# A change to a kernel

A Trainium2 kernel in raw Bass. Each change is traced through the code before it is run; then its result is given, and at the end why.

## The inputs

The reference program's inputs, by name, type and shape:

~~~text
x: float32 [3125, 256]
src: int32 [103125]
dst: int32 [103125]
edge_attr_8: float32 [103125, 8]
edge_weight: float32 [103125]
L0_gnn_Wq: float32 [256, 256]
L0_gnn_Wk: float32 [256, 256]
L0_gnn_Wv: float32 [256, 256]
L0_gnn_Wo: float32 [256, 256]
L0_ffn_router_w1: float32 [256, 128]
L0_ffn_router_b1: float32 [128]
L0_ffn_router_w2: float32 [128, 6]
L0_ffn_router_b2: float32 [6]
L0_ffn_expert_w1: float32 [6, 256, 256]
L0_ffn_expert_b1: float32 [6, 256]
L0_ffn_expert_w2: float32 [6, 256, 256]
L0_ffn_expert_b2: float32 [6, 256]
L0_ffn_expert_w3: float32 [6, 256, 256]
L0_ffn_expert_b3: float32 [6, 256]
L1_gnn_weight: float32 [256, 256]
L1_gnn_attn_l: float32 [4, 64]
L1_gnn_attn_r: float32 [4, 64]
L1_ffn_Wr: float32 [256, 8]
L1_ffn_br: float32 [8]
L1_ffn_W1: float32 [8, 256, 256]
L1_ffn_b1: float32 [8, 256]
L1_ffn_g1: float32 [8, 256]
L1_ffn_be1: float32 [8, 256]
L1_ffn_m1: float32 [8, 256]
L1_ffn_v1: float32 [8, 256]
L1_ffn_W2: float32 [8, 256, 256]
L1_ffn_b2: float32 [8, 256]
L1_ffn_g2: float32 [8, 256]
L1_ffn_be2: float32 [8, 256]
L1_ffn_m2: float32 [8, 256]
L1_ffn_v2: float32 [8, 256]
L1_ffn_Wo: float32 [8, 256, 256]
L1_ffn_bo: float32 [8, 256]
L2_gnn_W: float32 [2, 128, 256]
L2_gnn_b: float32 [2, 128]
L2_gnn_a: float32 [2, 256]
L2_ffn_weight: float32 [256, 256]
L2_ffn_bias: float32 [256]
L3_gnn_W: float32 [256, 256]
L3_gnn_b: float32 [256]
L3_ffn_gamma: float32 [256]
L3_ffn_beta: float32 [256]
L3_ffn_Wr: float32 [256, 8]
L3_ffn_br: float32 [8]
L3_ffn_W1: float32 [8, 256, 512]
L3_ffn_b1: float32 [8, 512]
L3_ffn_W2: float32 [8, 512, 256]
L3_ffn_b2: float32 [8, 256]
~~~

## The kernel

This version passes the check below. Parts that the changes do not touch are left out, as marked.

~~~python
import concourse.bass as bass
from concourse import mybir
from contextlib import ExitStack
fp32 = mybir.dt.float32
i32 = mybir.dt.int32
bf16 = mybir.dt.bfloat16
ALU = mybir.AluOpType
ACT = mybir.ActivationFunctionType
AX = mybir.AxisListType
P = 128
N = 3125
F = 256
# ... lines 13 to 22 left out
    def sb(self, name, shape, dt=fp32):
        return self.ctx.enter_context(self.nc.sbuf_tensor(f"{self.name}_{name}", shape, dt))
# ... lines 25 to 38 left out
def projection_phase(nc, name, ident_dram, a_dram, w_drams, out_drams, res_dram=None, bias_dram=None,
# ... lines 40 to 44 left out
    with ExitStack() as ctx:
        s = Scope(nc, ctx, name)
        ident = s.sb("ident", [P, P])
# ... lines 48 to 81 left out
        with nc.Block() as block:
            @block.sync
            def _(sp):
# ... lines 85 to 88 left out
                sp.dma_start(ident[:], ident_dram).then_inc(const_loaded, 16)
# ... lines 90 to 130 left out
            def _(pe):
                def turn(g):
# ... lines 133 to 135 left out
                    for t in range(GROUP):
                        for k in range(2):
                            c = (t * 2 + k) * P
                            last = nc.tensor.transpose(tp[:, c:c + P], xn[g % 2][:, t, k * P:(k + 1) * P], ident[:])
# ... lines 140 to 162 left out
            def _(dve):
                def fold():
                    at = nout
                    for v, (_, heads) in zip(dotv, dots):
                        for of in [w[:, k, :] for k in range(2)] + ([bias] if bias is not None else []):
                            dve.tensor_tensor(prod[:], of[:, 0:F], v[:], ALU.mult)
                            dve.drain()
                            dve.tensor_reduce(of[:, at:at + heads], prod[:].rearrange("p (h d) -> p h d", h=heads),
                                              AX.X, ALU.add)
# ... lines 172 to 231 left out
MIX = 4
def moe_phase(nc, name, ident_dram, left, right, x_dram, mixed_dram, out_dram, router, gate, w1, hidden_act, w2, w3, b3,
# ... lines 234 to 238 left out
    halves = [(0, 3), (3, GROUP)]
    routed = len(router) == 4
    with ExitStack() as ctx:
        s = Scope(nc, ctx, name)
        ident = s.sb("ident", [P, P])
# ... lines 244 to 266 left out
        score = s.sb("score", [P, TILES, MIX])
# ... lines 268 to 282 left out
        before = s.sb("before", [P, Ex, Ex])
# ... lines 284 to 290 left out
        total = s.sb("total", [P, TILES])
        if gate != "softmax":
            sel = s.sb("sel", [P, TILES, Ex])
            over = s.sb("over", [P, TILES, Ex, Ex])
# ... lines 295 to 338 left out
        loads = [(ident[:], ident_dram)]
# ... lines 340 to 356 left out
        feature_loads = [(to[:], of) for to, of in by_feature]
        with nc.Block() as block:
            @block.sync
            def _(sp):
                sp.dma_start(x2[0][:], rows(x_dram, 0, GROUP * P)).then_inc(row_loaded[0], 16)
                for to, of in loads:
                    sp.dma_start(to, of, allow_slow_non_contiguous=True).then_inc(const_loaded, 16)
                for to, of in feature_loads:
                    sp.dma_start(to, of, allow_slow_non_contiguous=True).then_inc(features_loaded, 16)
                sp.dma_start(x2[1][:], rows(x_dram, 1, GROUP * P)).then_inc(row_loaded[1], 16)
                for g in range(GROUPS):
                    sp.wait_ge(x_mixed, g + 1)
                    sp.dma_start(rows(mixed_dram, g, GROUP * P), x2[g % 2][:]).then_inc(mixed_stored, 16)
                    for to, of in weight_loads[g::GROUPS]:
                        sp.dma_start(to, of).then_inc(weights_loaded, 16)
# ... lines 372 to 396 left out
            def _(act):
                act.wait_ge(mix_shifted, 1)
                act.activation(alpha[:], score[:], ACT.Exp).then_inc(mix_ready, 1)
# ... lines 400 to 408 left out
                for g in range(GROUPS):
# ... lines 410 to 420 left out
                    if routed:
                        for i, (t0, t1) in enumerate(halves):
# ... lines 423 to 425 left out
                for i in range(exps):
                    act.wait_ge(shifted, i + 1)
                    act.activation(ex[:], z2[:], ACT.Exp).then_inc(exp_ready, 1)
                act.wait_ge(features_loaded, 16 * len(feature_loads))
                with act.Fori(0, GROUPS) as g:
                    j = 0
                    for e in range(Ex):
                        for layer, m_n in enumerate(sizes):
                            to = (h1, h2)[layer]
                            for t0, t1 in halves:
# ... lines 436 to 443 left out
            def _(pe):
                pe.wait_ge(const_loaded, 16 * len(loads))
                for g in range(GROUPS):
                    pe.wait_ge(xn_ready, norms * g + norms)
                    pe.wait_ge(xT_ready, g + 1)
                    for t in range(GROUP):
                        for k in range(2):
                            c = (t * 2 + k) * P
                            last = nc.tensor.transpose(pC[:, c:c + P], xn[:, t, k * P:(k + 1) * P], ident[:])
                    last.then_inc(turned, 1)
                    pe.wait_ge(xT_ready, g + 2)
                    if routed:
                        for i, (t0, t1) in enumerate(halves):
# ... lines 457 to 471 left out
                with pe.Fori(0, GROUPS) as g:
                    pe.wait_ge(hidden_ready, HID * g + 1)
                    j = 0
                    for e in range(Ex):
                        done = {}
                        for layer, m_n in enumerate(sizes):
                            w = (wa, wb)[layer]
                            for h, (t0, t1) in enumerate(halves):
# ... lines 480 to 492 left out
                        if e == 0:
                            pe.wait_ge(gates_ready, g + 1)
                            pe.wait_ge(combined, OUT * g + 1)
                            for t in range(GROUP):
                                last = nc.tensor.transpose(pC[0:Ex, t * P:(t + 1) * P], gates[:, t, :], ident[:])
# ... lines 498 to 516 left out
            def _(dve):
                def by_tile(v):
                    return v.rearrange("p (t a) -> p t a", a=1).to_broadcast([P, TILES, MIX])
                dve.tensor_tensor(score[:], left[:, :, F:F + MIX], right[:, :, F + MIX:F + 2 * MIX], ALU.add)
                dve.drain()
                dve.scalar_tensor_tensor(score[:], score[:], 0.01, score[:], ALU.mult, ALU.max)
                dve.drain()
                dve.tensor_reduce(mix_top[:], score[:], AX.X, ALU.max)
                dve.drain()
                dve.tensor_tensor(score[:], score[:], by_tile(mix_top[:]), ALU.subtract).then_inc(mix_shifted, 1)
# ... lines 527 to 547 left out
                dve.tensor_reduce(mix_top[:], alpha[:], AX.X, ALU.add)
# ... lines 549 to 553 left out
                def mix(g):
# ... lines 555 to 560 left out
                    dve.tensor_reduce(mean[:], mixed[:].rearrange("p t (h d) -> p t d h", h=MIX), AX.X, ALU.add)
# ... lines 562 to 567 left out
                for g in range(GROUPS):
                    mix(g)
                    dve.wait_ge(turned, g + 1)
                    for i in range(norms):
                        of = x2[g % 2] if i == 0 else xn
                        for t in range(GROUP):
                            dve.bn_stats(stats[:, t, :], of[:, t, :])
# ... lines 575 to 581 left out
                        for t in range(GROUP):
                            last = dve.tensor_scalar(xn[:, t, :], of[:, t, :], mv[:, t, 0:1], rstd[:, t:t + 1],
# ... lines 584 to 599 left out
                for i in range(exps):
                    if i == exps - 1 and gate != "softmax":
# ... lines 602 to 604 left out
                        dve.tensor_tensor(over[:], zj, ze, ALU.is_gt)
# ... lines 606 to 610 left out
                        dve.tensor_tensor(over[:], over[:], same[:], ALU.add)
                        dve.drain()
                        dve.tensor_reduce(sel[:], over[:], AX.X, ALU.add)
                        dve.drain()
                        dve.tensor_scalar(sel[:], sel[:], 1.5, None, ALU.is_lt)
                    dve.tensor_reduce(top[:], z[:], AX.X, ALU.max)
# ... lines 617 to 622 left out
                    dve.tensor_reduce(total[:], ex[:], AX.X, ALU.add)
                    dve.drain()
                    dve.reciprocal(total[:], total[:])
                    dve.drain()
                    dve.tensor_tensor((all_gates if i == exps - 1 else z)[:], ex[:], wide(total), ALU.mult)
# ... lines 628 to 656 left out
def sparse_moe_phase(nc, name, ident_dram, before_dram, x_dram, out_dram, sorted_dram, router, gate, w1, act_1, b1,
# ... lines 658 to 663 left out
    BLOCKS = TILES + Ex
# ... lines 665 to 667 left out
    with ExitStack() as ctx:
        s = Scope(nc, ctx, name)
        ident = s.sb("ident", [P, P])
# ... lines 671 to 707 left out
        prior = s.sb("prior", [P, Ex, Ex])
# ... lines 709 to 712 left out
        over = s.sb("over", [P, GROUP, Ex, Ex])
# ... lines 714 to 729 left out
        count = s.sb("count", [P, BLOCKS + 1], i32)
# ... lines 731 to 738 left out
        total = s.sb("total", [P, 1], i32)
# ... lines 740 to 803 left out
        consts = [(ident[:], ident_dram), (earlier[:], before_dram), (rb[:], across(router[-1], Ex))]
# ... lines 805 to 826 left out
        def block_total(eng):
            return eng.value_load(total[0:1, 0:1], min_val=1, max_val=BLOCKS)
        with nc.Block() as block:
            @block.sync
            def _(sp):
# ... lines 832 to 845 left out
                for to, of in consts:
                    sp.dma_start(to, of, allow_slow_non_contiguous=True).then_inc(const_loaded, 16)
# ... lines 848 to 851 left out
                for to, of in weights:
                    sp.dma_start(to, of, allow_slow_non_contiguous=True).then_inc(weights_loaded, 16)
# ... lines 854 to 890 left out
            def _(pool):
# ... lines 892 to 895 left out
                pool.iota(count[:], [[1, BLOCKS + 1]], base=0, channel_multiplier=0)
# ... lines 897 to 925 left out
            def _(act):
                act.wait_ge(pool_set, 1)
                act.wait_ge(const_loaded, 16 * len(consts))
                def exponentials(g):
                    for i in range(exps):
                        act.wait_ge(shifted, exps * g + i + 1)
                        act.activation(ex[:], z2[:], ACT.Exp).then_inc(exp_ready, 1)
# ... lines 933 to 965 left out
            def _(pe):
                pe.wait_ge(const_loaded, 16 * len(consts))
                pe.wait_ge(pool_set, 1)
                def turn_group(g):
# ... lines 970 to 972 left out
                    for t in range(GROUP):
                        for k in range(2):
                            c = (t * 2 + k) * P
                            last = nc.tensor.transpose(pX[:, c:c + P], xn[:, g * GROUP + t, k * P:(k + 1) * P], ident[:])
# ... lines 977 to 1036 left out
                def turn():
                    for a in range(2):
                        for k in range(2):
                            c = k * PAIR + a * P
                            last = nc.tensor.transpose(pX[:, c:c + P], xs[:, a, k * P:(k + 1) * P], ident[:])
# ... lines 1042 to 1071 left out
            def _(dve):
# ... lines 1073 to 1076 left out
                def norm(g):
                    dve.wait_ge(x_loaded[g], 16)
                    for i in range(norms):
                        of = x if i == 0 else xn
                        for t in range(GROUP):
                            dve.bn_stats(stats[:, t, :], of[:, g * GROUP + t, 0:F])
# ... lines 1083 to 1089 left out
                        for t in range(GROUP):
                            last = dve.tensor_scalar(xn[:, g * GROUP + t, 0:F], of[:, g * GROUP + t, 0:F], mv[:, t, 0:1],
# ... lines 1092 to 1102 left out
                def choose(g):
# ... lines 1104 to 1108 left out
                    for i in range(exps):
                        dve.tensor_reduce(top[:], z[:], AX.X, ALU.max)
                        dve.drain()
                        dve.tensor_tensor(z2[:], z[:], over_experts(top[:]), ALU.subtract).then_inc(shifted, 1)
                        if i == exps - 1:
                            zj = z[:].rearrange("p t (a e) -> p t a e", a=1).to_broadcast(pairs)
                            ze = z[:].rearrange("p t (e a) -> p t e a", a=1).to_broadcast(pairs)
                            dve.tensor_tensor(over[:], zj, ze, ALU.is_gt)
# ... lines 1117 to 1121 left out
                            dve.tensor_tensor(over[:], over[:], same[:], ALU.add)
                            dve.drain()
                            dve.tensor_reduce(both[:], over[:], AX.X, ALU.add)
# ... lines 1125 to 1131 left out
                        if i < exps - 1:
                            dve.tensor_reduce(top[:], ex[:], AX.X, ALU.add)
# ... lines 1134 to 1140 left out
                    dve.tensor_reduce(share[:, mine, 1], ex[:], AX.X, ALU.add)
# ... lines 1142 to 1150 left out
                    dve.tensor_reduce(xn[:, mine, CHOICE], numbered[:], AX.X, ALU.add)
# ... lines 1152 to 1154 left out
                def put(g):
# ... lines 1156 to 1167 left out
                    dve.tensor_reduce(place[:, :, mine], picked[:, :, mine, :], AX.X, ALU.add)
# ... lines 1169 to 1171 left out
                def plan():
# ... lines 1173 to 1187 left out
                    dve.tensor_copy(total[:], ends[:, Ex - 1:Ex])
# ... lines 1189 to 1193 left out
                    dve.tensor_reduce(expert[:], past[:], AX.X, ALU.add)
# ... lines 1195 to 1197 left out
                    dve.tensor_reduce(used[:], past[:], AX.X, ALU.add)
# ... lines 1199 to 1215 left out
                dve.tensor_copy(countf[:], count[:])
# ... lines 1217 to 1287 left out
def ffn0(nc, a, x, out, by_expert):
    p = "L0_ffn_"
    sparse_moe_phase(nc, "ffn0", a["ident"], a["before"], x, out, by_expert[0:6 * REGION, :],
# ... lines 1291 to 1293 left out
def ffn1(nc, a, left, right, x, mixed, out):
    p = "L1_ffn_"
    moe_phase(nc, "ffn1", a["ident"], left, right, x, mixed, out, (a[p + "Wr"], a[p + "br"]), "softmax", a[p + "W1"],
              [(ACT.Relu, *(a[p + n + str(i)] for n in ("b", "g", "be", "m", "v"))) for i in (1, 2)],
              a[p + "W2"], a[p + "Wo"], a[p + "bo"])
def ffn3(nc, a, x, slab, out, by_expert):
    p = "L3_ffn_"
    sparse_moe_phase(nc, "ffn3", a["ident"], a["before"], x, out, by_expert, (a[p + "Wr"], a[p + "br"]),
                     "top2_softmax", a[p + "W1"], ACT.Gelu, a[p + "b1"], None, None, a[p + "W2"], a[p + "b2"],
                     inner_norm=(a[p + "gamma"], a[p + "beta"]), slab=slab)
R = 8
SETS = 4
LAG = 2
SLOTS = 64
MAIN = SLOTS // R
ALL_TILES = TILES + 3
N_EXTRA, EXTRA_BASE = 0, 1
NODE, START, DEGREE, TARGET = 0, 1, 2, 3
EDGE_ROWS = -(-E // P)
BUCKETS = P
HEADS = 8
HD = F // HEADS
MSG = HEADS * (HD + 1)
STATE = MSG + HEADS
EDGE = 1 + HEADS
BIG = 1e30
SCALE = float(HD) ** 0.5
ALL_BODIES = TILES * MAIN + 2 * SETS + SETS
# ... lines 1322 to 1350 left out
def front_phase(nc, name, a, ends_dram, keys_dram, order_dram, perm, counts, natural, place, main_bodies, edges, kv_dram,
                q_dram):
    with ExitStack() as ctx:
        s = Scope(nc, ctx, name)
        before = s.sb("before", [P, P])
# ... lines 1356 to 1378 left out
        total = s.sb("total", [P, BUCKETS])
# ... lines 1380 to 1389 left out
        ident = s.sb("ident", [P, P])
# ... lines 1391 to 1432 left out
        with nc.Block() as block:
            @block.sync
            def _(sp):
# ... lines 1436 to 1439 left out
                sp.dma_start(ident[:], a["ident"]).then_inc(const_loaded, 16)
# ... lines 1441 to 1517 left out
            def _(pe):
                def turn(g):
# ... lines 1520 to 1522 left out
                    for t in range(GROUP):
                        for k in range(2):
                            c = (t * 2 + k) * P
                            last = nc.tensor.transpose(tp[:, c:c + P], xn[g % 2][:, t, k * P:(k + 1) * P], ident[:])
# ... lines 1527 to 1563 left out
            def _(dve):
# ... lines 1565 to 1602 left out
                for g in range(GROUPS):
# ... lines 1604 to 1609 left out
                    dve.tensor_reduce(within[:, tiles_of(g)], below[:], AX.X, ALU.add)
# ... lines 1611 to 1625 left out
                dve.tensor_tensor_scan(run[:].rearrange("p b k -> p (b k)"), again[:].rearrange("p b k -> p (b k)"),
                                       hot[:].rearrange("p b k -> p (b k)"), 0.0, ALU.mult, ALU.add)
                dve.drain()
                dve.tensor_copy(mine[:].rearrange("p (b a) -> p b a", a=1), run[:, :, TILES - 1:TILES])
                dve.drain().then_inc(mine_ready, 1)
                dve.tensor_copy(record[:, :, START], start[:, 0:TILES])
                dve.tensor_copy(record[:, :, DEGREE], deg[:])
                dve.tensor_copy(natural[:, :, 0], start[:, 0:TILES])
                dve.tensor_copy(natural[:, :, 1], deg[:])
                dve.wait_ge(prefix_ready, 1)
                dve.tensor_copy(total[:], p_count[:, BUCKETS:2 * BUCKETS])
                dve.drain()
                dve.tensor_tensor_scan(offset[:], onesf[:], total[:], 0.0, ALU.mult, ALU.add)
                dve.drain()
                dve.scalar_tensor_tensor(offset[:], offset[:], -1.0, total[:], ALU.add, ALU.subtract)
                dve.drain()
                dve.tensor_tensor(offset[:], offset[:], p_count[:, 0:BUCKETS], ALU.add)
                dve.drain()
                for g in range(GROUPS):
                    of = run[:, :, tiles_of(g)]
                    dve.tensor_tensor(of, of, offset[:].rearrange("p (b a) -> p b a", a=1).to_broadcast([P, BUCKETS, GROUP]),
                                      ALU.add)
                    dve.drain()
                    dve.tensor_tensor(of, of, hot[:, :, tiles_of(g)], ALU.mult)
                    dve.drain()
                    dve.tensor_reduce(rankf[:, tiles_of(g)], of.rearrange("p b k -> p k b"), AX.X, ALU.add)
                    dve.drain()
                    dve.tensor_copy(place[:, tiles_of(g)], rankf[:, tiles_of(g)])
                    dve.drain().then_inc(place_ready, 1)
                for k in range(3):
                    dve.tensor_copy(perm[:, TILES + k, NODE:NODE + 1], node[:, 0:1])
                    dve.tensor_copy(perm[:, TILES + k, START:TARGET], spare[:, k, START:TARGET])
                    dve.tensor_copy(perm[:, TILES + k, TARGET:TARGET + 1], node[:, TILES:TILES + 1])
                measure(3)
                scale(3)
                measure(4)
                dve.wait_ge(perm_loaded, 16)
                dve.tensor_copy(degf[:], perm[:, 0:TILES, DEGREE]).then_inc(degf_ready, 1)
                dve.wait_ge(most_ready, 1)
                dve.memset(workf[:], 1.0)
                dve.drain()
                dve.tensor_scalar(workf[:, 0:TILES], most[:], float(R - 1), float(R), ALU.add, ALU.max)
                dve.drain()
                dve.tensor_scalar(workf[:, TILES:ALL_TILES], workf[:, TILES:ALL_TILES], float(R - 1), None, ALU.add)
                dve.drain()
                dve.tensor_copy(bodies[:], workf[:])
                dve.drain()
                dve.tensor_scalar(bodies[:], bodies[:], R.bit_length() - 1, None, ALU.logical_shift_right)
                dve.drain()
                table = counts[:].rearrange("p (k c) -> p k c", c=2)
                dve.tensor_scalar(main_bodies[:], bodies[:, 0:TILES], float(MAIN), None, ALU.min)
                dve.tensor_scalar(table[:, :, N_EXTRA], bodies[0:1, :], float(MAIN), 0.0, ALU.subtract, ALU.max)
                dve.drain()
                dve.tensor_copy(workf[0:1, :], table[:, :, N_EXTRA])
                dve.drain()
                dve.tensor_tensor_scan(sumf[0:1, :], onesf[0:1, 0:ALL_TILES], workf[0:1, :], 0.0, ALU.mult, ALU.add)
                dve.drain()
                dve.tensor_tensor(sumf[0:1, :], sumf[0:1, :], workf[0:1, :], ALU.subtract)
                dve.drain()
                dve.tensor_copy(table[:, :, EXTRA_BASE], sumf[0:1, :])
                dve.drain().then_inc(done, 1)
                dve.wait_ge(done, 1)
                scale(4)
                for g in range(GROUPS):
                    mark_unused(dve, g)
def attention_phase(nc, name, a, perm, main_bodies, edges, kv_dram, q_dram, state_dram):
    with ExitStack() as ctx:
        s = Scope(nc, ctx, name)
        q = s.sb("q", [P, TILES, F])
        all_got = s.sb("got", [P, SETS, R, 2 * F])
# ... lines 1696 to 1702 stand in the diff
        peak = [out[k][:, MSG:STATE] for k in range(SETS)]
        ident = s.sb("ident", [P, P])
        number = s.sb("number", [P, ALL_BODIES])
        ones = s.sb("ones", [P, TILES])
        ends = s.sb("ends", [P, TILES])
        past = all_got[:].rearrange("p s r f -> p (s r f)")[:, 0:ALL_BODIES * TILES]\
            .rearrange("p (b t) -> p b t", t=TILES)
        tile = s.sb("tile", [P, ALL_BODIES])
        turn = s.sb("turn", [P, ALL_BODIES])
        first = s.sb("first", [P, ALL_BODIES])
        tile_of = s.sb("tile_of", [P, ALL_BODIES], i32)
        piece_of = s.sb("piece_of", [P, ALL_BODIES], i32)
        groups = s.sb("groups", [P, 1], i32)
        p_msg = [s.ps(f"p_msg{k}", [P, 512]) for k in range(SETS)]
        p_both = [s.ps(f"p_both{v}", [P, 512]) for v in range(2)]
        p_q = [p_both[v][:, 0:F] for v in range(2)]
        p_weight = [p_both[v][:, F:F + R * HEADS] for v in range(2)]
        const_loaded = s.sem("const_loaded")
        number_set = s.sem("number_set")
        plan_ready = s.sem("plan_ready")
        q_loaded = s.sem("q_loaded")
        index_ready = s.sem("index_ready")
        gathered = [s.sem(f"gathered{k}") for k in range(SETS)]
        released = [s.sem(f"released{k}") for k in range(SETS)]
        pool_waited = s.sem("pool_waited")
        staged = s.sem("staged")
        shifted = s.sem("shifted")
        weights_ready = s.sem("weights_ready")
        keep_ready = s.sem("keep_ready")
        summed = s.sem("summed")
        out_ready = s.sem("out_ready")
        stored = s.sem("stored")
        all_stored = s.sem("all_stored")
        bias = edges[:].bitcast(fp32).rearrange("p t s c -> p (t s) c")
        source = edges[:].rearrange("p t s c -> p (t s) c")
        def group_count(eng):
            return eng.value_load(groups[0:1, 0:1], min_val=1, max_val=TILES * MAIN // SETS)
        with nc.Block() as block:
            @block.sync
            def _(sp):
                sp.dma_start(ident[:], a["ident"]).then_inc(const_loaded, 16)
                sp.wait_ge(plan_ready, 1)
                with sp.Fori(0, group_count(sp)) as g:
                    for k in range(SETS):
                        b = g * SETS + k
                        t = sp.value_load(tile_of[0:1, bass.ds(b, 1)], min_val=0, max_val=TILES)
                        sp.wait_ge(out_ready, b + (LAG + 1))
                        sp.wait_ge(stored, 16 * b + 16 * SETS)
                        sp.dma_start(state_dram[bass.ds(t * P, P), :], out[k][:]).then_inc(stored, 16)
                sp.wait_ge(stored, group_count(sp) * (16 * SETS) + 16 * SETS)
                sp.sem_inc(all_stored, 1)
            @block.gpsimd
            def _(pool):
                pool.iota(number[:], [[1, ALL_BODIES]], base=0, channel_multiplier=0, allow_small_or_imprecise_dtypes=True)
                pool.drain().then_inc(number_set, 1)
                for k in range(SETS):
                    pool.sem_inc(released[k], 1)
                pool.sem_inc(stored, 16 * SETS)
                pool.sem_inc(summed, LAG)
                pool.sem_inc(keep_ready, 1)
                for k in range(TILES):
                    pool.indirect_dma_start(out=q[:, k, :], out_offset=None, in_=q_dram,
                                            in_offset=rows_at(perm[:, k, NODE:NODE + 1])).then_inc(q_loaded, 16)
                def wait_apart(sem, value):
                    pool.wait_ge(sem, value)
                    pool.sem_inc(pool_waited, 1)
                wait_apart(plan_ready, 1)
                with pool.Fori(0, group_count(pool)) as g:
                    for k in range(SETS):
                        wait_apart(index_ready, g * SETS + (k + 1))
                        wait_apart(released[k], g + 1)
                        for r in range(R):
                            pool.indirect_dma_start(out=got[k][:, r, :], out_offset=None, in_=kv_dram,
                                                    in_offset=rows_at(index[k][:, r:r + 1])).then_inc(gathered[k], 16)
            @block.scalar
            def _(act):
                def piece(b):
                    return act.value_load(piece_of[0:1, bass.ds(b, 1)], min_val=0, max_val=TILES * MAIN - 1)
                def find_index(b, k):
                    at = piece(b)
                    act.activation(index[k][:], source[:, bass.ds(at * R, R), 0], ACT.Copy).then_inc(index_ready, 1)
                def stage(b, v):
                    at = piece(b)
                    act.activation(p_q[v].rearrange("p (a n) -> p a n", a=1), q[:, bass.ds(at // MAIN, 1), :],
                                   ACT.Copy, scale=SCALE)
                    act.activation(prod[v][:, :, :, HD], bias[:, bass.ds(at * R, R), 1:EDGE], ACT.Copy).then_inc(staged, 1)
                act.wait_ge(plan_ready, 1)
                for k in range(SETS):
                    find_index(k, k)
                act.wait_ge(q_loaded, 16 * TILES)
                stage(0, 0)
                with act.Fori(0, group_count(act)) as g:
                    for k in range(SETS):
                        b, v = g * SETS + k, k % 2
                        act.wait_ge(shifted, b + 1)
                        act.activation(p_weight[v], score[v][:, 0:R, :].rearrange("p r h -> p (r h)"),
# ... lines 1799 to 1805 stand in the diff
            def _(pe):
                pe.wait_ge(const_loaded, 16)
                pe.wait_ge(plan_ready, 1)
                with pe.Fori(0, group_count(pe)) as g:
                    for k in range(SETS):
# ... lines 1811 to 1820 stand in the diff
                def over(ap, shape, pattern, **kw):
                    return ap.rearrange(pattern, **kw).to_broadcast(shape)
                def plan():
                    every = [P, ALL_BODIES, TILES]
                    dve.memset(ones[:], 1.0)
                    dve.memset(score[0][:, R, :], -BIG)
                    for k in range(SETS):
# ... lines 1828 to 1834 stand in the diff
                    dve.wait_ge(number_set, 1)
                    dve.tensor_scalar(groups[:], ends[:, TILES - 1:TILES], float(SETS - 1), None, ALU.add)
                    dve.tensor_tensor(past[:], over(number[:], every, "p (b a) -> p b a", a=1),
                                      over(ends[:], every, "p (a t) -> p a t", a=1), ALU.is_ge)
                    dve.drain()
                    dve.tensor_scalar(groups[:], groups[:], SETS.bit_length() - 1, None, ALU.logical_shift_right)
                    dve.tensor_reduce(tile[:], past[:], AX.X, ALU.add)
                    dve.drain()
                    dve.tensor_tensor(past[:], past[:], over(main_bodies[:], every, "p (a t) -> p a t", a=1), ALU.mult)
                    dve.drain()
                    dve.tensor_reduce(turn[:], past[:], AX.X, ALU.add)
                    dve.drain()
                    dve.tensor_tensor(turn[:], number[:], turn[:], ALU.subtract)
                    dve.drain()
                    dve.tensor_scalar(first[:], turn[:], 0.0, -BIG, ALU.is_equal, ALU.mult)
                    dve.scalar_tensor_tensor(turn[:], tile[:], float(MAIN), turn[:], ALU.mult, ALU.add)
                    dve.drain()
                    dve.tensor_scalar(piece_of[:], turn[:], float(TILES * MAIN - 1), None, ALU.min)
                    dve.tensor_copy(tile_of[:], tile[:])
# ... lines 1854 to 1867 stand in the diff
                        b, v = g * SETS + k, k % 2
                        keys = got[k][:, :, 0:F].rearrange("p r (h d) -> p r h d", h=HEADS)
                        values = got[k][:, :, F:2 * F].rearrange("p r (h d) -> p r h d", h=HEADS)
                        wide = [P, R, HEADS, HD]
                        dve.wait_ge(gathered[k], g * (16 * R) + 16 * R)
                        dve.wait_ge(staged, b + 1)
                        dve.tensor_tensor(prod[v][:, :, :, 0:HD], keys,
                                          over(p_q[v], wide, "p (a h d) -> p a h d", a=1, h=HEADS), ALU.mult)
                        dve.drain()
                        dve.tensor_reduce(score[v][:, 0:R, :].rearrange("p r h -> p (r h)"),
                                          prod[v][:].rearrange("p r h d -> p (r h) d"), AX.X, ALU.add)
                        dve.drain()
                        dve.wait_ge(keep_ready, b + 1)
                        dve.wait_ge(stored, 16 * b + 16)
                        dve.tensor_reduce(peak[k], score[v][:].rearrange("p r h -> p h r"), AX.X, ALU.max)
# ... lines 1883 to 1896 stand in the diff
        record = s.sb("record", [P, 4], i32)
        own = s.sb("own", [P, F])
        state = s.sb("state", [P, STATE])
        edgef = s.sb("edgef", [P, 1])
        endf = s.sb("endf", [P, 1])
        edge = s.sb("edge", [P, 1], i32)
        taken = s.sb("taken", [P, 1])
        pen = s.sb("pen", [P, 1])
        one_edge = s.sb("one_edge", [P, EDGE], i32)
        row = s.sb("row", [P, 2 * F])
        prod = s.sb("prod", [P, F])
        score = s.sb("score", [P, 2, HEADS])
        top = s.sb("top", [P, HEADS])
        weight = s.sb("weight", [P, 2, HEADS])
        record_ready = s.sem("record_ready")
        own_loaded = s.sem("own_loaded")
        state_loaded = s.sem("state_loaded")
        edge_ready = s.sem("edge_ready")
        edge_loaded = s.sem("edge_loaded")
        row_loaded = s.sem("row_loaded")
        shifted = s.sem("shifted")
        weight_ready = s.sem("weight_ready")
        tile_done = s.sem("tile_done")
        stored = s.sem("stored")
        pool_waited = s.sem("pool_waited")
        def slots(eng, body):
            total = eng.value_load(counts[0:1, (ALL_TILES - 1) * 2 + EXTRA_BASE:(ALL_TILES - 1) * 2 + EXTRA_BASE + 1],
                                   min_val=0, max_val=E)
            with eng.If(total > 0):
                with eng.Fori(0, TILES) as t:
                    n = eng.value_load(counts[0:1, bass.ds(t * 2 + N_EXTRA, 1)], min_val=0, max_val=E)
                    base = eng.value_load(counts[0:1, bass.ds(t * 2 + EXTRA_BASE, 1)], min_val=0, max_val=E)
                    with eng.If(n > 0):
                        body(t, n, base)
        with nc.Block() as block:
            @block.gpsimd
            def _(pool):
                def tile(t, n, base):
                    pool.wait_ge(record_ready, t + 1)
                    pool.sem_inc(pool_waited, 1)
                    pool.indirect_dma_start(out=own[:], out_offset=None, in_=q_dram,
                                            in_offset=rows_at(record[:, NODE:NODE + 1])).then_inc(own_loaded, 16)
                    pool.dma_start(state[:], state_dram[bass.ds(t * P, P), :]).then_inc(state_loaded, 16)
                    with pool.Fori(0, n * R) as i:
                        at = base * R + i + 1
                        pool.wait_ge(edge_ready, at)
                        pool.sem_inc(pool_waited, 1)
                        pool.indirect_dma_start(out=one_edge[:], out_offset=None, in_=edges_dram,
                                                in_offset=rows_at(edge[:, 0:1])).then_inc(edge_loaded, 16)
                        pool.wait_ge(edge_loaded, at * 16)
                        pool.sem_inc(pool_waited, 1)
                        pool.indirect_dma_start(out=row[:], out_offset=None, in_=kv_dram,
                                                in_offset=rows_at(one_edge[:, 0:1])).then_inc(row_loaded, 16)
                    pool.wait_ge(tile_done, t + 1)
                    pool.sem_inc(pool_waited, 1)
                    pool.dma_start(state_dram[bass.ds(t * P, P), :], state[:]).then_inc(stored, 16)
                    pool.wait_ge(stored, t * 16 + 16)
                slots(pool, tile)
            @block.scalar
            def _(act):
                def tile(t, n, base):
                    with act.Fori(0, n * R) as i:
                        at = base * R + i + 1
                        act.wait_ge(shifted, at)
                        act.activation(weight[:].rearrange("p a h -> p (a h)"), score[:].rearrange("p a h -> p (a h)"),
                                       ACT.Exp).then_inc(weight_ready, 1)
                slots(act, tile)
            @block.vector
            def _(dve):
                sums = state[:, 0:MSG].rearrange("p (h d) -> p h d", h=HEADS)
                peak = state[:, MSG:STATE]
                def over(ap, n):
                    return ap.rearrange("p (h a) -> p h a", a=1).to_broadcast([P, HEADS, n])
                def tile(t, n, base):
# ... lines 1971 to 1980 left out
                    with dve.Fori(0, n * R) as i:
                        at = base * R + i + 1
# ... lines 1983 to 1991 left out
                        dve.tensor_reduce(score[:, 0, :], prod[:].rearrange("p (h d) -> p h d", h=HEADS), AX.X, ALU.add)
                        dve.drain()
                        dve.tensor_tensor(score[:, 0, :], score[:, 0, :], one_edge[:].bitcast(fp32)[:, 1:EDGE], ALU.add)
                        dve.drain()
                        dve.tensor_scalar(score[:, 0, :], score[:, 0, :], taken[:, 0:1], pen[:, 0:1], ALU.mult, ALU.add)
                        dve.drain()
                        dve.tensor_tensor(top[:], score[:, 0, :], peak, ALU.max)
                        dve.drain()
                        dve.tensor_tensor(score[:, 0, :], score[:, 0, :], top[:], ALU.subtract)
                        dve.tensor_tensor(score[:, 1, :], peak, top[:], ALU.subtract)
# ... lines 2002 to 2004 left out
                        dve.tensor_tensor(sums, sums, over(weight[:, 1, :], HD + 1), ALU.mult)
                        dve.tensor_tensor(prod[:].rearrange("p (h d) -> p h d", h=HEADS),
                                          row[:, F:2 * F].rearrange("p (h d) -> p h d", h=HEADS), over(weight[:, 0, :], HD),
                                          ALU.mult)
                        dve.drain()
                        dve.tensor_tensor(sums[:, :, 0:HD], sums[:, :, 0:HD], prod[:].rearrange("p (h d) -> p h d", h=HEADS),
                                          ALU.add)
                        dve.tensor_tensor(sums[:, :, HD], sums[:, :, HD], weight[:, 0, :], ALU.add)
# ... lines 2013 to 2015 left out
def own_rows(nc, s, loaded, state_dram, place, natural):
# ... lines 2017 to 2023 left out
    def normalize(dve, g, to, ready):
# ... lines 2025 to 2027 left out
        sums = raw[:, g * GROUP:(g + 1) * GROUP, 0:MSG].rearrange("p t (h d) -> p t h d", h=HEADS)
        dve.reciprocal(inv[:], sums[:, :, :, HD])
# ... lines 2030 to 2033 left out
        dve.tensor_tensor(to[:].rearrange("p t (h d) -> p t h d", h=HEADS), sums[:, :, :, 0:HD],
                          inv[:].rearrange("p t (h a) -> p t h a", a=1).to_broadcast([P, GROUP, HEADS, HD]), ALU.mult)
# ... lines 2036 to 2041 left out
def find_slots(nc, s, natural, links_dram, slots):
    low, high, weight = slots[:, 0], slots[:, 1], slots[:, 2]
# ... lines 2044 to 2057 left out
    def compute(dve, g):
        if g == 0:
# ... lines 2060 to 2062 left out
            dve.memset(weight[:, TILES:SLOT_TILES, :], 0.0)
# ... lines 2064 to 2067 left out
        if g == GROUPS - 2:
# ... lines 2069 to 2078 left out
            dve.tensor_copy(weight[:, real, :], link[:].bitcast(fp32)[:, :, :, 1])
            dve.drain()
    return gather, compute
def table_phase(nc, name, a, slots, count_rows, weight_slabs, xt_dram, left, right_rows):
# ... lines 2083 to 2085 left out
    BOTH = 2 * TILES
    HALF = CHUNK // 2
    AHEAD = 4
    TURNS = -(-BOTH // CHUNK)
    with ExitStack() as ctx:
        s = Scope(nc, ctx, name)
        ident = s.sb("ident", [P, P])
# ... lines 2093 to 2130 left out
        with nc.Block() as block:
            @block.sync
            def _(sp):
                sp.dma_start(ident[:], a["ident"]).then_inc(const_loaded, 16)
                for to, of in ((left_at, a["src"]), (right_at, a["dst"])):
                    sp.dma_start(to[:], of[0:NP, :].rearrange("(k p) a -> p (k a)", p=P),
# ... lines 2137 to 2162 left out
            def _(dve):
                dve.wait_ge(const_loaded, 16)
                dve.wait_ge(pool_set, 1)
                dve.tensor_copy(ident16[:], ident[:])
# ... lines 2167 to 2196 left out
            def _(pe):
                pe.wait_ge(ident_ready, 1)
                def turn_slots(i):
                    pe.wait_ge(slots_picked, i + 1)
                    for j in range(3):
                        last = nc.tensor.transpose(p_slot[:, j * P:(j + 1) * P],
                                                   picked[:, j].rearrange("p t s -> p (t s)"), ident[:])
# ... lines 2204 to 2224 left out
            def _(act):
                def read(i, v):
                    act.wait_ge(slab_stored, i * 16 + 16)
                    for c in range(CHUNKS):
                        act.wait_ge(pairs_summed, i * CHUNKS + (c + (AHEAD + 1)))
                        at = slice(c * CHUNK, (c + 1) * CHUNK)
                        of = p_pair[c % 2][:, :, 0:HALF * 2 * BOTH].rearrange("p b (r n) -> p n b r", r=HALF)
                        act.activation(count_slab[:, :, at].rearrange("p n (b r) -> p n b r", b=2), of[:, 0:BOTH], ACT.Copy)
                        act.activation(weight_slab[v][:, :, at].rearrange("p n (b r) -> p n b r", b=2),
                                       of[:, BOTH:2 * BOTH], ACT.Copy).then_inc(pairs_read, 1)
# ... lines 2235 to 2242 left out
def spill_phase(nc, name, perm, counts, src_dram, weight_dram, count_table, weight_table):
    with ExitStack() as ctx:
# ... lines 2245 to 2255 left out
        weight = s.sb("weight", [P, 1])
# ... lines 2257 to 2268 left out
        def slots(eng, body):
            total = eng.value_load(counts[0:1, (ALL_TILES - 1) * 2 + EXTRA_BASE:(ALL_TILES - 1) * 2 + EXTRA_BASE + 1],
                                   min_val=0, max_val=E)
            with eng.If(total > 0):
# ... lines 2273 to 2277 left out
            return total
        with nc.Block() as block:
            @block.gpsimd
            def _(pool):
                def tile(t, n, base):
                    with pool.Fori(0, n * R) as i:
                        at = base * R + i + 1
# ... lines 2285 to 2288 left out
                        pool.indirect_dma_start(out=weight[:], out_offset=None, in_=weight_dram,
# ... lines 2290 to 2295 left out
                        pool.indirect_dma_start(out=weight_table, in_=weight[:], in_offset=None,
# ... lines 2297 to 2302 left out
            def _(dve):
                def tile(t, n, base):
# ... lines 2305 to 2319 left out
                    with dve.Fori(0, n * R) as i:
                        at = base * R + i + 1
# ... lines 2322 to 2336 left out
                        dve.tensor_tensor(weight[:], weight[:], taken[:], ALU.mult)
# ... lines 2338 to 2342 left out
def edge_phase(nc, name, rows_dram, cells_of, x_dram, out_dram, numbers_dram):
    HEADS = 2
    HD = F // HEADS
    C = HD + 1
    PER = 512 // C
    PASSES = 3
    BLOCKS = -(-TILES // PASSES)
# ... lines 2350 to 2352 left out
    with ExitStack() as ctx:
# ... lines 2354 to 2358 left out
        value = s.sb("value", [P, BLOCKS * HEADS, HD])
# ... lines 2360 to 2368 left out
        low = s.sb("low", [P, BLOCKS * HEADS * HD])
# ... lines 2370 to 2386 left out
        out_ready = s.sem("out_ready")
# ... lines 2388 to 2390 left out
        with nc.Block() as block:
            @block.sync
            def _(sp):
# ... lines 2394 to 2403 left out
                for n, (b0, b1) in enumerate(passes):
                    if n > 0:
                        sp.wait_ge(out_ready, n)
# ... lines 2407 to 2410 left out
                sp.wait_ge(out_ready, PASSES)
# ... lines 2412 to 2422 left out
            def _(act):
                act.wait_ge(rows_loaded, 16)
                act.activation(fade[:], h[:, :, F + HEADS:F + 2 * HEADS], ACT.Exp, scale=-0.2).then_inc(fade_ready, 1)
                act.wait_ge(rows_ready, 1)
                for n, (b0, b1) in enumerate(passes):
                    w = (b1 - b0) * P
                    with act.Fori(0, GROUPS) as g:
                        for k in range(GROUP):
# ... lines 2431 to 2434 left out
                            for v in range(HEADS):
                                act.wait_ge(exps_used, (g * GROUP + (n * TILES + k)) * HEADS + (v + 1))
                                act.activation(steep[v][:, 0:w], number[:, v, b0 * P:b1 * P], ACT.Exp, scale=-0.8,
                                               bias=minus[:, bass.ds(g * GROUP + k, 1), v]).then_inc(exps_ready, 1)
                    act.wait_ge(low_ready, n + 1)
                    act.activation(low[:, 0:(b1 - b0) * F], low[:, 0:(b1 - b0) * F], ACT.Exp).then_inc(low_exp, 1)
            @block.tensor
            def _(pe):
                pe.wait_ge(zero_set, 1)
                pe.wait_ge(rows_ready, 1)
                for n, (b0, b1) in enumerate(passes):
# ... lines 2446 to 2450 left out
                    with pe.Fori(0, GROUPS) as g:
                        for k in range(GROUP):
                            for v in range(HEADS):
                                pe.wait_ge(edge_ready, (g * GROUP + (n * TILES + k)) * HEADS + (v + 1))
                                of = edge[v]
                                for b in range(b1 - b0):
# ... lines 2457 to 2459 left out
                                    last = nc.tensor.matmul(p_sum[:, to:to + C], of[:, b * P:(b + 1) * P],
# ... lines 2461 to 2467 left out
            def _(dve):
# ... lines 2469 to 2473 left out
                dve.tensor_tensor(hs[:, :, :, 0:HD], h[:, :, 0:F].rearrange("p t (h d) -> p t h d", h=HEADS),
                                  fade[:].rearrange("p t (h a) -> p t h a", a=1).to_broadcast([P, TILES, HEADS, HD]), ALU.mult)
                dve.tensor_copy(hs[:, :, :, HD], fade[:])
                dve.drain().then_inc(rows_ready, 1)
                for n, (b0, b1) in enumerate(passes):
# ... lines 2479 to 2499 left out
                    for u0, u1, of in parts(HD, C):
                        dve.tensor_copy(inv[:, u0:u1].rearrange("p (u a) -> p u a", a=1), of)
# ... lines 2502 to 2508 left out
                    for u0, u1, of in parts(0, HD):
                        dve.tensor_tensor(value[:, u0:u1, :], of,
                                          inv[:, u0:u1].rearrange("p (u a) -> p u a", a=1).to_broadcast([P, u1 - u0, HD]),
                                          ALU.mult)
                    dve.drain().then_inc(sums_read, 1)
                    dve.tensor_scalar(low[:, 0:units * HD], vf, 0.0, None, ALU.min).then_inc(low_ready, 1)
# ... lines 2515 to 2517 left out
                    dve.scalar_tensor_tensor(xf, low[:, 0:units * HD], -1.0, xf, ALU.add, ALU.add)
                    dve.drain().then_inc(out_ready, 1)
def build_program(nc, a, out):
    def dram(name, shape, dt=fp32):
        return nc.dram_tensor(name, shape, dt, kind="Internal").ap()
    ident = a["ident"]
# ... lines 2524 to 2536 left out
    with nc.sbuf_tensor("perm", [P, ALL_TILES, 4], i32) as perm, \
            nc.sbuf_tensor("counts", [1, ALL_TILES * 2], i32) as counts, \
# ... lines 2539 to 2545 left out
        overflow_phase(nc, "over", perm, counts, a["edges"], kv, q, state)
        projection_phase(nc, "wo", ident, None, [a["L0_gnn_Wo"]], [xs[1]], res_dram=xs[0],
                         normalize=lambda s, loaded: own_rows(nc, s, loaded, state, place, natural))
        ffn0(nc, a, xs[1], xs[2], by_expert)
        with nc.sbuf_tensor("left", [P, TILES, F + 8], fp32) as left, \
                nc.sbuf_tensor("right", [P, TILES, F + 8], fp32) as right:
            with nc.sbuf_tensor("slots", [P, 3, SLOT_TILES, SLOTS], fp32) as slots:
                projection_phase(nc, "xt", ident, xs[2], [a["L1_gnn_weight"]], [xt],
# ... lines 2554 to 2558 left out
        projection_phase(nc, "h", ident, xs[4], [a["L2_gnn_W"]], [h], bias_dram=a["L2_gnn_b"],
                         dots=((a["L2_gnn_a_src"], 2), (a["L2_gnn_a_dst"], 2)))
        edge_phase(nc, "gnn2", h, count_rows, xs[4], xs[5], numbers)
        projection_phase(nc, "ffn2", ident, xs[5], [a["L2_ffn_weight"]], [xs[6]], res_dram=xs[5],
                         bias_dram=a["L2_ffn_bias"])
        projection_phase(nc, "hw", ident, xs[6], [a["L3_gnn_W"]], [hw])
    ffn3(nc, a, xs[6], (hw, weight_slabs, a["L3_gnn_b"]), out, by_expert)
def lay_out(inputs):
# ... lines 2567 to 2592 left out
    a["ident"] = np.eye(P, dtype=np.float32)
# ... lines 2594 to 2607 left out
~~~

## The check

Each version is built for the chip and then run in the instruction-level simulator with its race detector on. The run must end, and the outputs must be finite and agree with the reference within bounds. A version can fail by a data race, a semaphore race, a deadlock, NaN or inf, wrong values, a read of memory that it has not written, or a refusal by the build. The simulator fills memory that was never written with NaN and refuses most reads of bytes that still belong to an earlier tile.

## Change 1, to the kernel above

~~~diff
--- before.py
+++ after.py
@@ -1696,7 +1696,9 @@
         got = [all_got[:, k] for k in range(SETS)]
         index = [s.sb(f"index{k}", [P, R], i32) for k in range(SETS)]
         prod = [s.sb(f"prod{v}", [P, R, HEADS, HD + 1]) for v in range(2)]
-        msg = [s.sb(f"msg{k}", [P, R, HEADS, HD + 1]) for k in range(SETS)]
+        msg = [s.sb(f"msg{k}", [P, R, HEADS, HD]) for k in range(SETS)]
+        weight = [s.sb(f"weight{k}", [P, R, HEADS]) for k in range(SETS)]
+        weight_sum = s.sb("weight_sum", [P, HEADS])
         score = [s.sb(f"score{v}", [P, R + 1, HEADS]) for v in range(2)]
         keep = [s.sb(f"keep{k}", [P, HEADS]) for k in range(SETS)]
         out = [s.sb(f"out{k}", [P, STATE]) for k in range(SETS)]
@@ -1799,7 +1801,7 @@
                                        ACT.Exp).then_inc(weights_ready, 1)
                         act.activation(score[1 - v][:, R, :], peak[k], ACT.Identity, bias=first[:, bass.ds(b + 1, 1)])
                         act.activation(keep[k][:], score[v][:, R, :], ACT.Exp)
-                        act.activation(msg[k][:, :, :, HD], score[v][:, 0:R, :], ACT.Exp).then_inc(keep_ready, 1)
+                        act.activation(weight[k][:], score[v][:, 0:R, :], ACT.Exp).then_inc(keep_ready, 1)
                         stage(b + 1, 1 - v)
                         find_index(b + SETS, k)
             @block.tensor
@@ -1811,10 +1813,10 @@
                         b = g * SETS + k
                         pe.wait_ge(released[k], g + 2)
                         pe.wait_ge(keep_ready, b + 2)
-                        for r in range(R):
-                            last = nc.tensor.matmul(p_msg[k][:, 0:MSG], ident[:],
-                                                    msg[k][:, r].rearrange("p h d -> p (h d)"),
-                                                    start=(r == 0), stop=(r == R - 1))
+                        for r in range(0, R, 2):
+                            last = nc.tensor.matmul(p_msg[k][:], ident[:],
+                                                    msg[k][:, r:r + 2].rearrange("p r h d -> p (r h d)"),
+                                                    start=(r == 0), stop=(r == R - 2))
                         last.then_inc(summed, 1)
             @block.vector
             def _(dve):
@@ -1828,7 +1830,8 @@
                         dve.memset(out[k][:], 0.0)
                         dve.memset(keep[k][:], 0.0)
                     for k in range(SETS - LAG, SETS):
-                        dve.memset(p_msg[k][:, 0:MSG], 0.0)
+                        dve.memset(p_msg[k][:], 0.0)
+                        dve.memset(weight[k][:], 0.0)
                     dve.drain()
                     dve.tensor_tensor_scan(ends[:], ones[:], main_bodies[:], 0.0, ALU.mult, ALU.add)
                     dve.drain()
@@ -1854,14 +1857,20 @@
                     dve.drain().then_inc(plan_ready, 1)
                 def by_head(ap):
                     return ap[:, 0:MSG].rearrange("p (h d) -> p h d", h=HEADS)
-                def merge(k, count):
-                    of = out[k % SETS]
+                def keep_part(k):
+                    dve.tensor_reduce(weight_sum[:], weight[k % SETS][:].rearrange("p r h -> p h r"), AX.X, ALU.add)
+                    dve.tensor_tensor(by_head(out[k % SETS]), by_head(out[(k - 1) % SETS]),
+                                      over(keep[k % SETS][:], [P, HEADS, HD + 1], "p (h a) -> p h a", a=1), ALU.mult)
+                def add_sums(k, count):
+                    of = by_head(out[k % SETS])
+                    halves = p_msg[k % SETS][:].rearrange("p (r h d) -> p r h d", r=2, h=HEADS)
+                    dve.drain()
+                    dve.tensor_tensor(of[:, :, HD], of[:, :, HD], weight_sum[:], ALU.add)
                     dve.wait_ge(summed, count)
-                    dve.tensor_tensor(by_head(of), by_head(out[(k - 1) % SETS]),
-                                      over(keep[k % SETS][:], [P, HEADS, HD + 1], "p (h a) -> p h a", a=1), ALU.mult)
-                    dve.drain()
-                    dve.tensor_tensor(of[:, 0:MSG], of[:, 0:MSG], p_msg[k % SETS][:, 0:MSG], ALU.add)
-                    dve.drain().then_inc(out_ready, 1)
+                    for i in range(2):
+                        dve.tensor_tensor(of[:, :, 0:HD], of[:, :, 0:HD], halves[:, i], ALU.add)
+                        last = dve.drain()
+                    last.then_inc(out_ready, 1)
                 plan()
                 with dve.Fori(0, group_count(dve)) as g:
                     for k in range(SETS):
@@ -1883,14 +1892,16 @@
                         dve.drain()
                         dve.tensor_tensor(score[v][:], score[v][:], over(peak[k], [P, R + 1, HEADS], "p (a h) -> p a h", a=1),
                                           ALU.subtract).then_inc(shifted, 1)
+                        keep_part(k - LAG)
                         dve.wait_ge(weights_ready, b + 1)
-                        dve.tensor_tensor(msg[k][:, :, :, 0:HD], values,
+                        dve.tensor_tensor(msg[k][:], values,
                                           over(p_weight[v], wide, "p (r h a) -> p r h a", h=HEADS, a=1),
                                           ALU.mult).then_inc(released[k], 1)
-                        merge(k - LAG, b + 1)
+                        add_sums(k - LAG, b + 1)
                 total = group_count(dve) * SETS
                 for late in range(LAG):
-                    merge(late - LAG, total + (late + 1))
+                    keep_part(late - LAG)
+                    add_sums(late - LAG, total + (late + 1))
 def overflow_phase(nc, name, perm, counts, edges_dram, kv_dram, q_dram, state_dram):
     with ExitStack() as ctx:
         s = Scope(nc, ctx, name)
~~~

### Trace

1. The diff, hunk by hunk.
 - Buffers: `msg[k]` shrinks to [P, R, HEADS, HD]; new `weight[k]` (four, [P, 8, 8]) and a single `weight_sum` [P, 8].
 - Scalar: the last Exp of a body writes `weight[k]` instead of `msg[k][..., HD]`, and still raises `keep_ready`.
 - Tensor: four matmuls of two slots each fill all of `p_msg[k]`, with start at r=0 and stop at r=6.
 - Plan: memsets cover all of `p_msg[2..3]` and also `weight[2..3]`.
 - Vector: `merge` splits into `keep_part` (reduce of `weight`, scaling by `keep`) and `add_sums` (adds `weight_sum`, waits on `summed`, adds two halves).
 - Loop: `keep_part(k - LAG)` moves before the `weights_ready` wait. The tail calls `keep_part` then `add_sums` twice.

2. Shapes and banks. F = 256, HEADS = 8, HD = 32. Two slots give 2*8*32 = 512 fp32, exactly 2 KiB. The Trainium skill (PSUM) allows 512 output columns in one bank. `p_msg[k]` is [P, 512], so each of the four tiles has its own bank, and the two `p_both` tiles take two more. The start matmul writes all 512 columns, and r = 2, 4, 6 accumulate on the same columns. Slots 0, 2, 4, 6 land in half 0 and slots 1, 3, 5, 7 in half 1; `halves[:, 0]` and `halves[:, 1]` are both added. The sum of eight slots is complete. Each vector add takes one PSUM operand. `msg` loses 256 bytes per buffer, which covers `weight` at 256 bytes each; `weight_sum` costs 32 more, so growth is negligible.

3. First bodies. At b = 0, `keep_part(-2)` uses `weight[2]`, `keep[2]`, `out[2]` and `out[1]`. The plan zeroes `weight[2]` and every `keep` and `out`, then drains. At b = 1 the index is -1, so `weight[3]`, also zeroed. `p_msg[2]` and `p_msg[3]` are zeroed over 512 columns, so both halves are defined. At b = 2, `keep_part(0)` uses `weight[0]`, written by body 0. No unwritten bytes are read.

4. Does `keep_part` in the loop see finished `weight` and `keep`? `pool.sem_inc(keep_ready, 1)` starts the count at 1, and body j raises it to j + 2. Body b executes `dve.wait_ge(keep_ready, b + 1)`, which means bodies 0..b-1 are done. `keep_part` needs body b-2. At b = 6 the wait is for 7, so body 5 is done and body 4 is needed. Closed by that wait, which stands before the peak reduce.

5. Could the scalar engine overwrite `weight` or `keep` under the reader? Body b's reader uses slot (b-2)%4, next written in body b+2 after `act.wait_ge(shifted, b + 3)`. The vector queue raises that two bodies later, after several drains in `add_sums`. Closed by that wait on `shifted`.

6. `out` slots. `wait_ge(stored, 16*b + 16)` with an initial 64 means b-3 stores have landed, bodies 0..b-4. `keep_part` overwrites the columns of body b-6, already stored. It reads body b-3's sums, finished by the last drain of the previous `add_sums`. The store of body b-2 waits for `out_ready` at b+1, raised only by the final drain of its `add_sums`, so partial sums are never stored.

7. Vector neighbours. The reduce into `weight_sum` and the scaling into `out` are followed by `dve.drain()` before `of[:, :, HD]` is updated. That update is not drained before the first add on `of[:, :, 0:HD]`, but the columns are disjoint. Each half is followed by a drain, so half 1 reads finished half 0. `weight_sum` is rewritten only after those drains.

8. `msg` and `p_msg` reuse. Tensor body b waits for `released[k]` at g + 2, raised by body b's product, which follows the drained `add_sums` of body b-2, the reader of body b-4's sums. The product into `msg[k]` follows the previous body's wait `summed >= b`; with initial 2, that covers tensor bodies 0..b-3, hence b-4. Both are ordered.

9. The tail, with T = `total`. Take T = 8 for numbers. In the last body, b = 7, the vector engine has waited `keep_ready >= 8` (bodies 0..6), `weights_ready >= 8` and `summed >= 8` (tensor bodies 0..5).
 - late = 0: `keep_part(-2)` needs body 6, covered by `keep_ready >= 8`. Then `add_sums` waits `summed >= 9`, meaning tensor bodies 0..6.
 - late = 1: `keep_part(-1)` reads `weight[3]` and `keep[3]` of body 7. They are complete when `keep_ready` reaches 9. What wait implies that?

10. Candidates for the missing order. `summed >= 9` reaches only tensor body 6, which waited `pe.wait_ge(keep_ready, 8)`. `weights_ready >= 8` is raised by the Exp into `p_weight`, issued before the `keep[k]` and `weight[k]` activations; it says nothing of them. `group_count(dve)` is a value load of `groups` with no wait. `stored` is not waited for in the tail. The wait that does cover body 7 is `summed >= 10`, because tensor body 7 waits for `keep_ready >= 9`; it stands inside `add_sums(-1, 10)`, after `keep_part(-1)` has read both buffers. The removed `merge` had `dve.wait_ge(summed, count)` ahead of the multiplication by `keep`, and that cover is lost.

11. Consequence. The scalar writes of `keep[3]` and `weight[3]` for the last body and the vector reads in the last `keep_part` have no semaphore path between them. The Trainium skill's overview calls the engines independent processors, synchronised only through semaphores. In time the scalar engine probably finishes first, since the vector engine still runs a large product and a merge, so values would likely be right; the unordered pair exists on every schedule nonetheless.

12. Weighing. Shapes, banks, initial contents and the loop's own orders hold. No cycle appears: no wait became stronger. The one fault is the tail read of `keep[3]` and `weight[3]`, certain whatever the body count, and a race detector is expected to report it as a data race.

Verdict before the run: it fails with a data race (chance of passing: 5 in 100).

### Result

The version failed with a data race.

~~~text
RaceCondition: Single-core race (core 0)
READ(gnn0_weight3) without proper synchronization with prior op WRITE(gnn0_weight3) which is Activation instruction #860, but this READ is only synchronized with Activation instructions through #857.
Prior Instruction I-1705 : ACT Activation out=[dt.float32@gnn0_weight3_set:[[64, 128], [1, 64]]] in=[dt.float32@gnn0_score1_set:[[72, 128], [1, 64]], 0, 1, 0] func=ActivationFunctionType.Exp  update:S[gnn0_keep_ready]++1
Current Instruction I-2011 : DVE TensorReduce out=[dt.float32@gnn0_weight_sum_set:[[8, 128], [1, 8]]] in=[dt.float32@gnn0_weight3_set:[[64, 128], [1, 8], [8, 8]]] op=AluOpType.add axis=AxisListType.X 
~~~

## Trying a fix

Steps 9 and 10 found this fault: WRITE #860 on `gnn0_weight3` is the last body's `weight[k]` Exp, and #857 is its `p_weight` Exp, the one `weights_ready` covers. The tail's I-2011 needs `keep_ready` at `total + 1`, which covers `keep[3]` too.

~~~diff
--- before.py
+++ after.py
@@ -1900,4 +1900,5 @@
                         add_sums(k - LAG, b + 1)
                 total = group_count(dve) * SETS
+                dve.wait_ge(keep_ready, total + 1)
                 for late in range(LAG):
                     keep_part(late - LAG)
~~~

The initial 1 plus one increment per body makes `total + 1` the final count, so both tail calls of `keep_part` follow every scalar write of `keep` and `weight`. The last increment needs only `shifted`, already raised, so no cycle forms, and no increment stays uncounted. The remaining risk is a second fault hidden behind the first; the loop's waits and drains, recounted, show none. Chance of passing: 91 in 100.

The patched version passed the check.

The run confirms that the wait closes the reported race and that no second fault shows in the simulator; the patched version was not run on a chip. It cures the fault and keeps the whole change. It orders slightly more than needed: `keep_part(-2)` needs only `keep_ready` at `total`, yet now follows the last body's scalar writes too. The cover of `keep[3]` was not tested alone.

## Why change 1 failed

The rule is that a read on one engine needs a semaphore path from the write on another, and a wait inside a loop body gives one only for the increments it counts and for what those increments prove complete. The old `merge` read `keep` after its `summed` wait, and the tensor engine's own `keep_ready` wait carried the order through it. On a chip, where by the Trainium skill's overview the engines run independently and unsynced access is a real hazard, old weights could be read.

The trace in hindsight. Steps 9 and 10 decided it and hold when recounted with T = 8: `keep_ready >= 8` from an initial 1 covers bodies 0..6, `summed >= 9` from an initial 2 covers tensor bodies 0..6, and body 7 needs `keep_ready >= 9`. The report concerns the weights only; a race on `keep[3]`, expected by the same count, was not reported separately. The patched version passed with the same loop, banks and initial memsets, so the doubts closed in steps 2 to 8 raised no report in the simulator. Step 11's guess about timing on a chip remains untested.

To carry over. When a merge is split and its first part moves ahead of a wait, recount in the epilogue as well which wait covers each buffer that part reads: a wait in the loop body may cover this buffer only for earlier bodies, and the last body's writes may have been covered only by the wait now left behind.
